# A change to a kernel

A Trainium2 kernel in raw Bass. Each change is traced through the code before it is run; then its result is given, and at the end why.

## The inputs

From the reference program:

~~~python
kernel_name = 'mk_adaln_attn_ffn_d1_seqx_r8_3fd736'
~~~

The reference program's inputs, by name, type and shape:

~~~text
x: float32 [4, 256, 256]
cond_2048: float32 [4, 256]
L0_cond_W_ih: float32 [256, 768]
L0_cond_W_hh: float32 [256, 768]
L0_cond_b_ih: float32 [768]
L0_cond_b_hh: float32 [768]
L0_attn_Wq: float32 [256, 2048]
L0_attn_bq: float32 [2048]
L0_attn_Wk: float32 [256, 2048]
L0_attn_bk: float32 [2048]
L0_attn_Wv: float32 [256, 2048]
L0_attn_bv: float32 [2048]
L0_attn_Wo: float32 [2048, 256]
L0_attn_bo: float32 [256]
L0_cond2_W_emb: float32 [256, 512]
L0_cond2_b_emb: float32 [512]
L0_cond2_g_norm: float32 [256]
L0_cond2_W_qkv: float32 [256, 768]
L0_cond2_g_q: float32 [16]
L0_cond2_g_k: float32 [16]
L0_cond2_W_out: float32 [256, 256]
L0_ffn_gate_w: float32 [16, 256]
L0_ffn_expert_gate_up: float32 [16, 352, 256]
L0_ffn_expert_down: float32 [16, 256, 176]
L0_ffn_shared_gate_up: float32 [1408, 256]
L0_ffn_shared_down: float32 [256, 704]
L0_ffn_shared_gate_vec: float32 [1, 256]
~~~

## The kernel

This version passes the check below. Parts that the changes do not touch are left out, as marked.

~~~python
from contextlib import ExitStack
import numpy as np
import concourse.bass as bass
from concourse import mybir
P = 128
F32 = mybir.dt.float32
F32R = mybir.dt.float32r
BF16 = mybir.dt.bfloat16
ACT = mybir.ActivationFunctionType
ALU = mybir.AluOpType
AX = mybir.AxisListType
B, T, D = 4, 256, 256
J = D // P
NT = B * T
TILES = NT // P
HALF = 512
H2, DH2 = 16, 16
TC = T // P
E, TOPK, INTER, SHARED = 16, 4, 176, 704
HID = E * INTER + SHARED
NCH = -(-HID // P)
H1, DH1 = 16, 128
QB = T // H1
LEADING = 2 * QB
BLOCKS = 1
U = BLOCKS * QB
class Count:
    def __init__(self, sem):
        self.sem, self.n = sem, 0
    def inc(self, instruction, by=1):
# ... lines 31 to 41 left out
def ahead(nc, stack, tag, shapes, sems, place=None):
    tensors = cut(place, shapes.values()) if place is not None else [
        stack.enter_context(nc.sbuf_tensor(f"{n}_{tag}", s, F32)) for n, s in shapes.items()]
    held = dict(zip(shapes, tensors))
    for name in sems:
        held[name] = stack.enter_context(nc.semaphore(f"{name}_{tag}"))
    return held
def gru_block(nc, dram, wq, gruT, QT, load_ahead):
    with ExitStack() as ctx:
        def sb(name, shape, dt=F32):
            return ctx.enter_context(nc.sbuf_tensor(name, shape, dt))
        def sem(name):
            return ctx.enter_context(nc.semaphore(name))
        xT, wih, whh, *whh_rest = cut(QT[:].rearrange("p h b t c -> p (h b t c)"),
                                      [[P, J, NT]] + 4 * [[P, J, 3 * D]])
        whh_part = sb("whh_part", [P, 3, J, 3 * D], BF16)
        bias_ih = sb("bias_ih", [P, 6])
# ... lines 59 to 73 left out
        bank = [ctx.enter_context(nc.psum_tensor(f"gb{i}", [P, HALF], F32)) for i in range(7)]
        R, Z, N = bank[4:7]
# ... lines 76 to 84 left out
        def high(ap):
            return ap.bitcast(BF16)[:, 1::2]
        def part(par, q):
            return hs[:, par, q, 1::2]
        def part_high(par, q):
            return hs[:, par, q, :].bitcast(BF16)[:, 3::4]
        block = ctx.enter_context(nc.Block())
        @block.sync
        def _(sp):
            sp.dma_start(xT[:, :, 0:HALF], dram["xT"][:, :, 0:HALF]).then_inc(loaded["x0"], 16)
            sp.dma_start(wih, dram["wih"]).then_inc(loaded["wih"], 16)
            sp.dma_start(xT[:, :, HALF:NT], dram["xT"][:, :, HALF:NT]).then_inc(loaded["x1"], 16)
            sp.dma_start(whh, dram["whh"]).then_inc(loaded["whh"], 16)
            for dst, name in ((bias_ih, "bias_ih"), (bias_hh, "bias_hh"), (condT, "condT"),
                              (ident, "ident")):
                sp.dma_start(dst[:], dram[name]).then_inc(loaded["small"], 16)
            sp.dma_start(wq, dram["wq"]).then_inc(loaded["wq"], 16)
            load_ahead(sp)
        @block.tensor
        def _(pe):
            pe.wait_ge(loaded["x0"], 16)
            pe.wait_ge(loaded["wih"], 16)
            for n in range(12):
# ... lines 108 to 112 left out
                for j in range(J):
                    mm = pe.matmul(bank[n % 4][:], wih[:, j, m * P:(m + 1) * P],
                                   xT[:, j, half * HALF:(half + 1) * HALF],
                                   start=(j == 0), stop=(j == J - 1))
                mm.then_inc(gi_psum, 1)
# ... lines 118 to 164 left out
        def _(act):
            act.wait_ge(bias_ready, 1)
            for n in range(12):
                m, half = n % 6, n // 6
                gate, mi = m // 2, m % 2
                act.wait_ge(gi_psum, n + 1)
                c0 = gate * 8 + mi * B + half * 2
                out = gates[0][:, :, c0:c0 + 2].rearrange("p t b -> p b t")
                bias = bias_g[:, m:m + 1] if gate < 2 else bias_ih[:, m:m + 1]
                nc.scalar.activation(out, bank[n % 4][:].rearrange("p (b t) -> p b t", b=2),
                                     ACT.Identity, bias=bias).then_inc(gi_sbuf, 1)
            def query(place, c, n):
                act.wait_ge(q_psum, n + 1)
                dst = QT[:, bass.ds(place, 1)].rearrange("p o b t c -> p (o b) t c")
                nc.scalar.activation(dst[:, :, :, c],
                                     bank[(c + 1) % 2][:, 0:B * QB].rearrange("p (b t) -> p b t", b=B),
                                     ACT.Identity, bias=wq[:, c, J * P:J * P + 1]) \
                                         .then_inc(q_read, 1)
            with act.Fori(0, T // U) as i:
                for k in range(U):
                    t = i * U + k
                    act.wait_ge(r_sum_ready, t + 1)
                    nc.scalar.activation(r_scan[:, 3::4], r_sum[:], ACT.Sigmoid) \
                        .then_inc(scan_in, 1)
                    act.wait_ge(z_sum_ready, t + 2)
                    nc.scalar.activation(z_gate[:], z_sum[:], ACT.Sigmoid).then_inc(z_ready, 1)
                    nc.scalar.activation(u_scan[:, 1::2], z_sum[:], ACT.Sigmoid, scale=-1.0)
                    act.wait_ge(npre_ready, t + 2)
                    nc.scalar.activation(nv_scan[:, 0::2], t_scan[:, 3::4],
                                         ACT.Tanh).then_inc(hin_ready, 1)
                    blk = i * BLOCKS + k // QB
                    query(blk + (k % QB > 0), (k - 1) % H1, blk * H1 + k % QB)
        @block.vector
        def _(dve):
# ... lines 199 to 244 left out
            with dve.Fori(0, T // U) as i:
                for k in range(U):
# ... lines 247 to 268 left out
                    nc.vector.tensor_tensor(part(nxt, 2), part(nxt, 1), part_high(nxt, 1),
                                            ALU.subtract).then_inc(h_ready, 1)
        @block.gpsimd
        def _(pool):
            nc.gpsimd.memset(gruT[:, :, :, 0:LEADING], 0.0).then_inc(h_stored, 1)
            pool.wait_ge(loaded["whh"], 16)
            for q, src in enumerate((whh, *whh_rest)):
                if q:
                    pool.wait_ge(whh_split, q)
                nc.gpsimd.tensor_copy(whh_part[:, q].rearrange("p j n -> p (j n)"),
                                      high(src.rearrange("p j n -> p (j n)"))) \
                                          .then_inc(whh_ready, 1)
            with pool.Fori(0, T // U) as i:
                for k in range(U):
                    t, nxt = i * U + k, 1 - k % 2
                    pool.wait_ge(h_new, t + 1)
                    nc.gpsimd.tensor_copy(
                        gruT[:, :, :, bass.ds(t + LEADING, 1)].rearrange("p j b o -> p (j b o)"),
                        part(nxt, 0)).then_inc(h_stored, 1)
# ... lines 288 to 299 left out
def attention_block(nc, dram, held, wq, gruT, QT, x1, load_ahead):
    scale = float(DH1) ** -0.5
    units = H1 * B
    with ExitStack() as ctx:
        def sb(name, shape, dt=F32):
            return ctx.enter_context(nc.sbuf_tensor(name, shape, dt))
        def sem(name):
            return ctx.enter_context(nc.semaphore(name))
# ... lines 308 to 331 left out
        acc = [ctx.enter_context(nc.psum_tensor(f"acc{i}", [P, HALF], F32)) for i in range(B)]
        S = [ctx.enter_context(nc.psum_tensor(f"S{i}", [P, HALF], F32)) for i in range(2)]
        TB = ctx.enter_context(nc.psum_tensor("TB", [P, HALF], F32))
        OB = ctx.enter_context(nc.psum_tensor("OB", [P, HALF], F32))
        const_in, x_in = held["const_in"], held["x_in"]
        wkv_in, wo_in = (held["wkv_in0"], held["wkv_in1"]), (held["wo_in0"], held["wo_in1"])
        q_psum, q_read = sem("q_psum_a"), sem("q_read_a")
        ones_ready, zeros_ready, g_hi_ready, g_lo_ready = (sem(n) for n in (
            "ones_ready", "zeros_ready_a", "g_hi_ready", "g_lo_ready"))
        wk_hi_written, wk_split, wo_hi_written, wo_split = (sem(n) for n in (
# ... lines 342 to 357 left out
        def _(sp):
            sp.wait_ge(q_read, H1 + 1)
            load_ahead(sp)
            def loads(i, h, par, last):
                if last:
                    return
                sp.wait_ge(op_done, 4 * h + 2)
                sp.dma_start(wo[:, 1 - par], dram["wo"][bass.ds(h + 1, 1)]
                             .rearrange("o p n -> (o p) n")).then_inc(wo_in[1 - par], 16)
                if isinstance(h, int) and h + 2 >= H1:
                    return
                sp.wait_ge(k_ready, 4 * h + 4)
                sp.wait_ge(v_psum, 4 * h + 4)
                sp.dma_start(wkv[:, par], dram["wkv"][bass.ds(h + 2, 1)]
                             .rearrange("o p n -> (o p) n")).then_inc(wkv_in[par], 16)
            heads(sp, loads)
        @block.tensor
        def _(pe):
# ... lines 376 to 441 left out
            pe.wait_ge(g_lo_ready, B)
            pe.wait_ge(zeros_ready, 5)
            def head(i, h, par, last):
                for b in range(B):
# ... lines 446 to 483 left out
        def _(act):
            def key(par, b, bank, n):
                act.wait_ge(k_psum, n + 1)
                nc.scalar.activation(kh[:, par, b, :], bank[:, 0:T], ACT.Identity,
                                     bias=wkv[:, par, 2 * J * P:2 * J * P + 1]).then_inc(k_ready, 1)
            def exps(n, par):
                act.wait_ge(nmax_ready, n + 1)
                for tc in range(TC):
                    c = slice(tc * P, (2 * tc + 1) * P)
                    a = nc.scalar.activation(probs[:, par, c], logits[:, par, c], ACT.Exp,
                                             bias=nmax[:, par, tc:tc + 1],
                                             accum_out=rsum[:, par, tc:tc + 1])
                a.then_inc(exp_done, 1)
            for b in range(B):
                nc.scalar.activation(g_hi[:, :, b, :], gruT[:, :, b, LEADING:],
                                     ACT.Copy).then_inc(g_hi_ready, 1)
            for b in range(B):
                key(0, b, (OB, S[1])[b % 2], b)
                for n in left_after[b]:
                    place, c = H1 + (n > 0), (n - 1) % H1
                    act.wait_ge(q_psum, n + 1)
                    nc.scalar.activation(QT[:, place, :, :, c],
                                         acc[n % B][:, 0:B * QB].rearrange("p (b t) -> p b t", b=B),
                                         ACT.Identity,
                                         bias=wq[:, c, J * P:J * P + 1]).then_inc(q_read, 1)
            exps(0, 0)
            def head(i, h, par, last):
                for b in range(B):
                    u = h * 4 + b
                    if not (last and b == B - 1):
                        if isinstance(h, int) or b > 0:
                            act.wait_ge(t_psum, u)
                        exps(u + 1, (b + 1) % 2)
                    if not last:
                        key(1 - par, b, S[b % 2], u + 4)
                    if b == 0:
                        act.wait_ge(wo_in[par], 16 * i + 16)
                    act.wait_ge(op_done, u + 2)
                    act.wait_ge(o_psum, u + 1)
                    nc.scalar.activation(oT_hi[:], OB[:, 0:T], ACT.Identity,
                                         bias=wo[:, par, D:D + 1]).then_inc(oT_hi_ready, 1)
            heads(act, head)
        @block.vector
        def _(dve):
            nc.vector.memset(ones[:], 1.0).then_inc(ones_ready, 1)
            nc.vector.memset(waiter[:], 0.0).then_inc(oT_ready, 1)
            nc.vector.memset(zeros[:], 0.0).then_inc(zeros_ready, 1)
            dve.wait_ge(zeros_ready, 1)
            for dst in (wo_hi[:, 1, :], wo_lo[:, 1, :], oT_hi[:], oT_lo[:]):
                nc.vector.tensor_copy(dst, zeros[:]).then_inc(zeros_ready, 1)
            for b in range(B):
                dve.wait_ge(g_hi_ready, b + 1)
                nc.vector.tensor_tensor(g_lo[:, :, b, :], gruT[:, :, b, LEADING:],
                                        g_hi[:, :, b, :].bitcast(F32),
                                        ALU.subtract).then_inc(g_lo_ready, 1)
            def value(par, b, n, bank):
                dve.wait_ge(v_psum, n + 1)
                nc.vector.tensor_copy(vh[:, par, b, :], bank[:, 0:TC * DH1]).then_inc(v_ready, 1)
            def maxima(n, par, bank):
                dve.wait_ge(s_psum, n + 1)
                nc.vector.memset(waiter[:], 0.0)
                for tc in range(TC):
                    c = slice(tc * P, (2 * tc + 1) * P)
                    a = nc.vector.tensor_tensor_reduce(
                        out=logits[:, par, c], in0=bank[:, c], in1=mask[:, c], scale=scale,
                        scalar=-3.0e38, op0=ALU.add, op1=ALU.max, accum_out=rmax[:, par, tc:tc + 1])
                a.then_inc(max_ready, 1)
                dve.wait_ge(max_ready, n + 1)
                nc.vector.tensor_scalar(nmax[:, par, :], rmax[:, par, :], -1.0, None,
                                        ALU.mult).then_inc(nmax_ready, 1)
            def inverse(n, par):
                dve.wait_ge(exp_done, n + 1)
                nc.vector.reciprocal(rinv[:, par, :], rsum[:, par, :]).then_inc(rinv_ready, 1)
            for b in range(B):
                value(0, b, b, (TB, S[0])[b % 2])
            maxima(0, 0, S[0])
            inverse(0, 0)
            def head(i, h, par, last):
                for b in range(B):
                    u = h * 4 + b
                    nxt = (b + 1) % 2
                    if not (last and b == B - 1):
                        maxima(u + 1, nxt, S[nxt])
                    dve.wait_ge(t_psum, u + 1)
                    nc.vector.tensor_copy(probsT[:], TB[:, 0:3 * P]).then_inc(pT_ready, 1)
                    if not (last and b == B - 1):
                        inverse(u + 1, nxt)
                    dve.wait_ge(oT_hi_ready, u + 1)
                    nc.vector.memset(waiter_o[:], 0.0)
                    nc.vector.scalar_tensor_tensor(out=oT_lo[:], in0=OB[:, 0:T],
                                                   scalar=wo[:, par, D:D + 1],
                                                   in1=oT_hi[:].bitcast(F32), op0=ALU.add,
                                                   op1=ALU.subtract).then_inc(oT_ready, 1)
                    if not last:
                        value(1 - par, b, u + 4, TB)
            heads(dve, head)
            dve.wait_ge(x_in, 16)
            dve.wait_ge(op_done, units + 2)
            for b in range(B):
                nc.vector.tensor_tensor(x1[:, 2 * b:2 * b + 2, :].rearrange("p a d -> p (a d)"),
                                        acc[b][:], x1[:, 2 * b:2 * b + 2, :]
                                        .rearrange("p a d -> p (a d)"), ALU.add) \
                                            .then_inc(x1_ready, 1)
        @block.gpsimd
        def _(pool):
            def query(h, par):
                if isinstance(h, int):
                    src = QT[:, h + 2].rearrange("p b r c -> p b (r c)")
                else:
                    src = QT[:, bass.ds(h + 2, 1)].rearrange("p o b r c -> p (o b) (r c)")
                nc.gpsimd.tensor_copy(qh[:, par], src).then_inc(qh_ready, 1)
            def weights(n, par):
                pool.wait_ge(rinv_ready, n + 1)
                for tc in range(TC):
                    c = slice(tc * P, (2 * tc + 1) * P)
                    a = nc.gpsimd.tensor_tensor(
                        probs[:, par, c], probs[:, par, c],
                        rinv[:, par, tc:tc + 1].to_broadcast([P, (tc + 1) * P]), ALU.mult)
                a.then_inc(p_ready, 1)
            def split(raw, hi, lo, loaded, count, written, n, done):
                pool.wait_ge(loaded, count)
                nc.gpsimd.tensor_tensor(waiter_p[:], raw[0:1, 0:1], raw[0:1, 0:1], ALU.add)
                nc.gpsimd.tensor_copy(hi, raw).then_inc(written, 1)
                pool.wait_ge(written, n)
                nc.gpsimd.tensor_tensor(lo, raw, hi.bitcast(F32), ALU.subtract).then_inc(done, 1)
            def split_key(par, count, n):
                split(wkv[:, par, 0:J * P], wk_hi[:, par, :], wk_lo[:, par, :], wkv_in[par], count,
                      wk_hi_written, n, wk_split)
            def split_out(par, count, n):
                split(wo[:, par, 0:D], wo_hi[:, par, :], wo_lo[:, par, :], wo_in[par], count,
                      wo_hi_written, n, wo_split)
            query(0, 0)
            split_out(0, 16, 1)
            split_key(1, 16, 1)
            weights(0, 0)
            def head(i, h, par, last):
                for b in range(B):
                    u = h * 4 + b
                    if b == 0 and not last:
                        pool.wait_ge(s_psum, u + 1)
                        query(h + 1, 1 - par)
                    if b == 2 and not isinstance(h, int):
                        split_key(par, 16 * i + 32, h + 2)
                    if b == 3 and not last:
                        split_out(1 - par, 16 * (i + par) + 16, h + 2)
                    if not (last and b == B - 1):
                        weights(u + 1, (b + 1) % 2)
            heads(pool, head)
ADALN_LOADS = ("wemb", "bemb", "gnorm", "condT", "wqkv", "gqk", "wout", "ident", "parity")
# ... lines 633 to 640 left out
def adaln_block(nc, dram, held, x1, yT, load_ahead):
    eps, scale = 1e-6, float(DH2) ** -0.5
    PAIRS = TILES * H2 // 2
    RUN = 2 * TC + 1
    LEAD, PPT = 3, H2 // 2
    with ExitStack() as ctx:
        def sb(name, shape, dt=F32):
            return ctx.enter_context(nc.sbuf_tensor(name, shape, dt))
        def sem(name):
            return ctx.enter_context(nc.semaphore(name))
# ... lines 651 to 659 left out
        xn = sb("xn", [P, TILES, D])
        xnT = sb("xnT", [P, J, NT])
        qk = sb("qk", [P, TILES, 2 * D])
        sq = sb("sq", [P, 2, 2 * D])
# ... lines 664 to 666 left out
        v = sb("v", [P, TILES, H2 // 2, 2, 2, DH2])
        qT_hi, qT_lo = (sb(f"qT_{part}", [P, J, NT], F32R) for part in ("hi", "lo"))
        kT_hi, kT_lo = (sb(f"kT_{part}", [P, J, B, 2, T], F32R) for part in ("hi", "lo"))
        mx = sb("mx", [P, 4, 2])
# ... lines 671 to 673 left out
        probs = sb("probs2", [P, 4, 2, T])
        pT = sb("pT", [P, 4, HALF])
        oT = sb("oT2", [P, J, NT])
        bk = [ctx.enter_context(nc.psum_tensor(f"cb{i}", [P, HALF], F32)) for i in range(8)]
        w_in = held["w_in"]
# ... lines 679 to 695 left out
        def tile_cols(i):
            return slice(i * P, (i + 1) * P)
        @block.sync
        def _(sp):
            load_ahead(sp)
        @block.tensor
        def _(pe):
# ... lines 703 to 791 left out
            for n in range(4):
                m, half = n % 2, n // 2
                pe.wait_ge(ot_done, PAIRS // 8 * (half + 1))
                for j in range(J):
                    mm = pe.matmul(bk[4 + n][:], wout[:, j, m * P:(m + 1) * P],
                                   oT[:, j, half * HALF:(half + 1) * HALF],
                                   start=(j == 0), stop=(j == J - 1))
                mm.then_inc(y_psum, 1)
# ... lines 800 to 809 left out
        def _(act):
            act.wait_ge(emb_psum, 1)
            for m in range(4):
                nc.scalar.activation(emb[:, m, :], bk[7][:, m * B:(m + 1) * B], ACT.Identity,
                                     bias=bemb[:, m:m + 1]).then_inc(emb_act, 1)
            act.wait_ge(ss_ready, TILES + 1)
            nc.scalar.activation(rms[:], ss[:], ACT.Sqrt, bias=epst[:],
                                 scale=1.0 / D).then_inc(rms_ready, 1)
            act.wait_ge(gain_ready, 2)
            for n in range(B * J):
                b, j = n // J, n % J
                act.wait_ge(xt_psum, n + 1)
                nc.scalar.activation(xnT[:, j, b * T:(b + 1) * T], bk[n % 4][:, 0:T], ACT.Identity,
                                     bias=emb[:, J + j, b:b + 1],
                                     scale=gain[:, j, b:b + 1]).then_inc(xt_done, 1)
            for step in range(TILES + RUN):
                if step >= RUN and (step - RUN) % TC == 0:
                    b = (step - RUN) // TC
                    for j in range(J):
                        act.wait_ge(t_psum, 2 * J * b + j + 1)
                        nc.scalar.activation(qT_hi[:, j, b * T:(b + 1) * T], bk[j][:, 0:T],
                                             ACT.Copy).then_inc(tq_hi, 1)
                    for j in range(J):
                        act.wait_ge(t_psum, 2 * J * b + J + j + 1)
                        for e in range(2):
                            a = nc.scalar.activation(kT_hi[:, j, b, e, :], bk[J + j][:, 0:T],
                                                     ACT.Identity, scale=parity[:, e:e + 1])
                        a.then_inc(tk_hi, 1)
                if step < TILES:
                    act.wait_ge(qk_psum, step + 1)
                    nc.scalar.activation(qk[:, step, :], bk[4 + step % 2][:],
                                         ACT.Copy).then_inc(qk_done, 1)
                if step % TC == 0 and 0 < step <= TILES:
                    rows = slice(step - TC, step)
                    act.wait_ge(ss2_ready, step)
                    nc.scalar.activation(rms2[:, rows, :], ss2[:, rows, :], ACT.Sqrt, bias=epst[:],
                                         scale=1.0 / DH2).then_inc(rms2_ready, 1)
            for n in range(PAIRS + LEAD):
                if n >= LEAD and (n - LEAD) % 2:
                    transposed(act, n - LEAD)
                if n >= PAIRS:
                    continue
                act.wait_ge(nmx_ready, n + 1)
                if n >= 4:
                    act.wait_ge(tr_psum, n - 3)
                for e in range(2):
                    h = n % PPT * 2 + e
                    a = nc.scalar.activation(probs[:, n % 4, e, :], bk[n % 4][:, e * T:(e + 1) * T],
                                             ACT.Exp, bias=nmx[:, n % 4, e:e + 1], scale=scale,
                                             accum_out=rsum[:, n // PPT, h:h + 1])
                a.then_inc(exp_done, 1)
        @block.vector
        def _(dve):
            nc.vector.memset(epst[:], eps).then_inc(ss_ready, 1)
            for i in range(TILES):
                nc.vector.tensor_tensor_reduce(out=xn[:, i, :], in0=x1[:, i, :], in1=x1[:, i, :],
                                               scale=1.0, scalar=0.0, op0=ALU.mult, op1=ALU.add,
                                               accum_out=ss[:, i:i + 1]).then_inc(ss_ready, 1)
            dve.wait_ge(emb_act, 4)
            nc.vector.tensor_scalar(gain[:].rearrange("p j b -> p (j b)"),
                                    emb[:, 0:J, :].rearrange("p j b -> p (j b)"), 1.0, None,
                                    ALU.add).then_inc(gain_ready, 1)
            dve.wait_ge(gain_ready, 1)
            for j in range(J):
                a = nc.vector.tensor_scalar(gain[:, j, :], gain[:, j, :], gnorm[:, j:j + 1], None,
                                            ALU.mult)
            a.then_inc(gain_ready, 1)
            dve.wait_ge(rms_ready, 1)
            nc.vector.reciprocal(rstd[:], rms[:]).then_inc(rstd_ready, 1)
            dve.wait_ge(rstd_ready, 1)
            for i in range(TILES):
                nc.vector.tensor_scalar(xn[:, i, :], x1[:, i, :], rstd[:, i:i + 1], None,
                                        ALU.mult).then_inc(xn_ready, 1)
            dve.wait_ge(v_zero, 1)
            for step in range(TILES + RUN):
                if step >= RUN and (step - RUN) % TC == 0:
                    b = (step - RUN) // TC
                    for j in range(J):
                        cols = slice(b * T, (b + 1) * T)
                        dve.wait_ge(tq_hi, J * b + j + 1)
                        nc.vector.tensor_tensor(qT_lo[:, j, cols], bk[j][:, 0:T],
                                                qT_hi[:, j, cols].bitcast(F32),
                                                ALU.subtract).then_inc(tq_done, 1)
                    for j in range(J):
                        dve.wait_ge(tk_hi, J * b + j + 1)
                        for e in range(2):
                            a = nc.vector.scalar_tensor_tensor(
                                out=kT_lo[:, j, b, e, :], in0=bk[J + j][:, 0:T],
                                scalar=parity[:, e:e + 1], in1=kT_hi[:, j, b, e, :].bitcast(F32),
                                op0=ALU.mult, op1=ALU.subtract)
                        a.then_inc(tk_done, 1)
                i = step
                if step < TILES:
                    dve.wait_ge(v_psum, i + 1)
                    src = bk[6 + i % 2][:, 0:D].rearrange("p (n z d) -> p n z d", z=2, d=DH2)
                    for e in range(2):
                        a = nc.vector.tensor_copy(v[:, i, :, e, e, :], src[:, :, e, :])
                    a.then_inc(v_done, 1)
                normalised = step % TC == 0 and 0 < step <= TILES
                if normalised:
                    b, rows = step // TC - 1, slice(step - TC, step)
                    dve.wait_ge(rms2_ready, b + 1)
                    nc.vector.reciprocal(rstd2[:, rows, :], rms2[:, rows, :]) \
                        .then_inc(rstd2_ready, 1)
                if step < TILES:
                    dve.wait_ge(sq_ready, i + 1)
                    nc.vector.tensor_reduce(ss2[:, i, :],
                                            sq[:, i % 2].rearrange("p (h d) -> p h d", d=DH2),
                                            AX.X, ALU.add).then_inc(ss2_ready, 1)
                if normalised:
                    dve.wait_ge(rstd2_ready, b + 1)
                    i = b * TC
                    q3 = qk[:, i].rearrange("p (h d) -> p h d", d=DH2)
                    nc.vector.tensor_tensor(q3, q3, rstd2[:, i, :].unsqueeze(2)
                                            .to_broadcast([P, 32, DH2]),
                                            ALU.mult).then_inc(qn_part, 1)
                    dve.wait_ge(qn_part, b + 1)
                    nc.vector.tensor_tensor(qk[:, i], qk[:, i], gqk[:], ALU.mult) \
                        .then_inc(qn_dve, 1)
            def maxima(n):
                dve.wait_ge(sc_psum, n + 1)
                nc.vector.tensor_reduce(mx[:, n % 4, :], bk[n % 4][:].rearrange("p (e t) -> p e t", e=2),
                                        AX.X, ALU.max).then_inc(mx_ready, 1)
                dve.wait_ge(mx_ready, n + 1)
                nc.vector.tensor_scalar(nmx[:, n % 4, :], mx[:, n % 4, :], -scale, None,
                                        ALU.mult).then_inc(nmx_ready, 1)
            def out_rows(g):
                dve.wait_ge(pv_done, 4 * (g + 1))
                nc.vector.tensor_copy(oT[:, g % J, tile_cols(g // J)],
                                      bk[6 + g % 2][:, 0:P]).then_inc(ot_done, 1)
            def inverse(n):
                dve.wait_ge(exp_done, n + 1)
                heads = slice(n % PPT * 2, n % PPT * 2 + 2)
                nc.vector.reciprocal(rinv[:, n // PPT, heads],
                                     rsum[:, n // PPT, heads]).then_inc(rinv_ready, 1)
            for n in range(LEAD):
                maxima(n)
                if n:
                    inverse(n - 1)
            for n in range(PAIRS + 1):
                if n % 2 == 1:
                    transposed(dve, n - 1)
                if n + LEAD < PAIRS:
                    maxima(n + LEAD)
                if n + LEAD - 1 < PAIRS:
                    inverse(n + LEAD - 1)
                if n % 4 == 2 and n > 4:
                    out_rows(n // 4 - 1)
            out_rows(PAIRS // 4 - 1)
            for n in range(4):
                m, half = n % 2, n // 2
                dve.wait_ge(y_psum, n + 1)
                nc.vector.tensor_tensor(yT[:, m, half * HALF:(half + 1) * HALF], bk[4 + n][:],
                                        oT[:, m, half * HALF:(half + 1) * HALF],
                                        ALU.add).then_inc(y_done, 1)
        @block.gpsimd
        def _(pool):
            nc.gpsimd.memset(v[:], 0.0).then_inc(v_zero, 1)
            for step in range(TILES + 1):
                i = step
                if step < TILES:
                    pool.wait_ge(qk_done, i + 1)
                    if i >= 2:
                        pool.wait_ge(ss2_ready, i - 1)
                    nc.gpsimd.tensor_tensor(sq[:, i % 2], qk[:, i], qk[:, i],
                                            ALU.mult).then_inc(sq_ready, 1)
                if step % TC == 0 and step > 0:
                    b, i = step // TC - 1, step - 1
                    pool.wait_ge(rstd2_ready, b + 1)
                    q3 = qk[:, i].rearrange("p (h d) -> p h d", d=DH2)
                    nc.gpsimd.tensor_tensor(q3, q3, rstd2[:, i, :].unsqueeze(2)
                                            .to_broadcast([P, 32, DH2]),
                                            ALU.mult).then_inc(qn_part_pool, 1)
                    pool.wait_ge(qn_part_pool, b + 1)
                    nc.gpsimd.tensor_tensor(qk[:, i], qk[:, i], gqk[:], ALU.mult) \
                        .then_inc(qn_pool, 1)
            for n in range(PAIRS):
                pool.wait_ge(rinv_ready, n + 1)
                heads = slice(n % PPT * 2, n % PPT * 2 + 2)
                nc.gpsimd.tensor_tensor(probs[:, n % 4], probs[:, n % 4],
                                        rinv[:, n // PPT, heads].unsqueeze(2).to_broadcast([P, 2, T]),
                                        ALU.mult).then_inc(norm_done, 1)
def ffn_buffers(nc, stack):
    return ahead(nc, stack, "ffn", {"gw": [P, J, E + 1], "ident": [P, P], "wf": [P, 2, 7 * P]},
                 ("w_in", "wf_in0", "wf_in1"))
def ffn_loads(sp, dram, a):
    sp.dma_start(a["gw"][:], dram["gw"]).then_inc(a["w_in"], 16)
    sp.dma_start(a["ident"][:], dram["ident"]).then_inc(a["w_in"], 16)
    sp.dma_start(a["wf"][:, 0], dram["wf"][0]).then_inc(a["wf_in0"], 16)
    sp.dma_start(a["wf"][:, 1], dram["wf"][1]).then_inc(a["wf_in1"], 16)
def ffn_block(nc, dram, held, x1, yT, out):
    R17 = E + 1
    PAD = 4
    LO = 32
    with ExitStack() as ctx:
        def sb(name, shape, dt=F32):
            return ctx.enter_context(nc.sbuf_tensor(name, shape, dt))
        def sem(name):
            return ctx.enter_context(nc.semaphore(name))
        gw, ident = held["gw"], held["ident"]
        wf = held["wf"]
        w_hi = sb("w_hi", [P, 2, 6 * P], F32R)
        w_lo = sb("w_lo", [P, 2, 6 * P], F32R)
        select = sb("select", [2 * LO, 2, P], F32R)
        y_hi = sb("y_hi", [P, J, NT], F32R)
        y_lo = sb("y_lo", [P, J, NT], F32R)
        lg = sb("lg", [P, TILES, R17])
        mx = sb("mxr", [P, TILES])
        ex = sb("ex", [P, TILES, E])
        pr = sb("pr", [P, TILES, E + PAD])
        den = sb("den", [P, TILES])
        rden = sb("rden", [P, TILES])
        top = sb("top", [P, TILES, 8])
        rep = sb("rep", [P, TILES, E + PAD])
        cw = sb("cw", [P, TILES, R17])
        es = sb("es", [P, TILES])
        cw_hi = sb("cw_hi", [P, TILES, R17], F32R)
        cw_parts = sb("cw_parts", [P, TILES, 2 * LO])
        cwT = sb("cwT", [2 * LO, NT], F32R)
        act_g = sb("act_g", [P, 2, HALF])
        prod = sb("prod", [P, 2, HALF])
        hT = sb("hT", [P, 2, HALF])
        h_hi = sb("h_hi", [P, 2, HALF], F32R)
        h_lo = sb("h_lo", [P, 2, HALF], F32R)
        outT = sb("outT", [P, J, NT])
        waiter = sb("waiter_f", [1, 1])
        fin = sb("fin", [P, TILES, D])
        acc = [ctx.enter_context(nc.psum_tensor(f"fa{i}", [P, HALF], F32)) for i in range(4)]
        GB, UB, CB, XB = [ctx.enter_context(nc.psum_tensor(f"fb{i}", [P, HALF], F32))
                          for i in range(4)]
        w_in, wf_in = held["w_in"], (held["wf_in0"], held["wf_in1"])
        y_hi_ready, y_lo_ready = sem("y_hi_ready"), sem("y_lo_ready")
        lg_psum, chain, exps, cw_ready, ct_psum, ct_done, es_done = (sem(n) for n in (
            "lg_psum", "chain", "exps", "cw_ready", "ct_psum", "ct_done", "es_done"))
        gu_ready, zeros_ready, d_ready, d_done = (sem(n) for n in (
            "gu_ready", "zeros_ready", "d_ready", "d_done"))
        hi_written, d_hi_written = sem("hi_written"), sem("d_hi_written")
        g_psum, u_psum, c_psum = (sem(n) for n in ("g_psum", "u_psum", "c_psum"))
        g_act, prod_ready, h_made, hi_ready, lo_ready = (sem(n) for n in (
            "g_act", "prod_ready", "h_made", "hi_ready", "lo_ready"))
        out_read = [sem(f"out_read{hf}") for hf in range(2)]
        t_psum, fin_ready, stored = (sem(n) for n in (
            "t_psum3", "fin_ready", "stored"))
        block = ctx.enter_context(nc.Block())
        halves = [slice(0, HALF), slice(HALF, NT)]
        @block.sync
        def _(sp):
            with sp.Fori(0, NCH // 2 - 1) as i:
                for par in range(2):
                    sp.wait_ge(d_ready, i * 2 + par + 1)
                    sp.dma_start(wf[:, par], dram["wf"][bass.ds(i * 2 + 2 + par, 1)]
                                 .rearrange("o p n -> (o p) n")).then_inc(wf_in[par], 16)
            out_rows = out.rearrange("(i p) d -> p i d", p=P)
            for a in range(4):
                sp.wait_ge(fin_ready, a + 1)
                sp.dma_start(out_rows[:, 2 * a:2 * a + 2, :],
                             fin[:, 2 * a:2 * a + 2, :]).then_inc(stored, 16)
            sp.wait_ge(stored, 64)
        @block.tensor
        def _(pe):
            pe.wait_ge(w_in, 32)
            for i in range(TILES):
                for j in range(J):
                    mm = pe.matmul(XB[:, i * R17:(i + 1) * R17], yT[:, j, i * P:(i + 1) * P],
                                   gw[:, j, :], start=(j == 0), stop=(j == J - 1))
            mm.then_inc(lg_psum, 1)
            pe.wait_ge(cw_ready, 2)
            for i in range(TILES):
                mm = pe.matmul((GB, UB)[i // 4][0:2 * LO, (i % 4) * P:(i % 4 + 1) * P],
                               cw_parts[:, i, :], ident[:], start=True, stop=True)
            mm.then_inc(ct_psum, 1)
            pe.wait_ge(zeros_ready, 3)
            pe.wait_ge(lo_ready, 1)
            for a in range(4):
                mm = pe.matmul(acc[a][:], w_hi[:, 1, 4 * P:5 * P], h_hi[:, 1, :], start=True,
                               stop=False, skip_group_check=True)
            mm.then_inc(d_done, 1)
            pe.wait_ge(ct_done, 2)
            pe.wait_ge(y_lo_ready, 2)
            def product(dst, par, c0, hf, ready):
                n = 0
                for j in range(J):
                    cols = slice((c0 + j) * P, (c0 + j + 1) * P)
                    for w, y in ((w_hi, y_hi), (w_hi, y_lo), (w_lo, y_hi)):
                        mm = pe.matmul(dst[:], w[:, par, cols], y[:, j, halves[hf]],
                                       start=(n == 0), stop=(n == 3 * J - 1))
                        n += 1
                return mm.then_inc(ready, 1)
            def summed(par, hf):
                for m in range(J):
                    cols = slice((4 + m) * P, (5 + m) * P)
                    for w, h in ((w_hi, h_hi), (w_lo, h_hi), (w_hi, h_lo)):
                        mm = pe.matmul(acc[2 * m + hf][:], w[:, par, cols], h[:, hf, :],
                                       start=False, stop=False, skip_group_check=True)
                mm.then_inc(d_done, 1)
            with pe.Fori(0, NCH // 2) as i:
                for k in range(4):
                    par, hf, u = k // 2, k % 2, i * 4 + k
                    if hf == 0:
                        pe.wait_ge(gu_ready, i * 2 + par + 1)
                    pe.wait_ge(g_act, u + 1)
                    product(GB, par, 0, hf, g_psum)
                    pe.wait_ge(prod_ready, u + 1)
                    product(UB, par, J, hf, u_psum)
                    pe.wait_ge(h_made, u + 1)
                    pe.matmul(CB[:], select[:, par, :], cwT[:, halves[hf]],
                              start=True, stop=True).then_inc(c_psum, 1)
                    pe.wait_ge(lo_ready, u + 1)
                    if hf == 1:
                        pe.wait_ge(d_ready, i * 2 + par + 1)
                    summed((k - 1) % 4 // 2, (k - 1) % 2)
            pe.wait_ge(lo_ready, 2 * NCH + 1)
            summed(1, 1)
            for n in range(4):
                pe.wait_ge(out_read[n // 2], J)
                for k in range(4):
                    i, m = 2 * n + k // 2, k % 2
                    mm = pe.transpose((GB, UB, CB, XB)[n][:, k * P:(k + 1) * P],
                                      outT[:, m, i * P:(i + 1) * P], ident[:])
                mm.then_inc(t_psum, 1)
        @block.scalar
        def _(act):
            for hf in range(2):
                nc.scalar.activation(y_hi[:, :, halves[hf]], yT[:, :, halves[hf]],
                                     ACT.Copy).then_inc(y_hi_ready, 1)
            act.wait_ge(chain, 4)
            nc.scalar.activation(ex[:].rearrange("p i e -> p (i e)"),
                                 ex[:].rearrange("p i e -> p (i e)"), ACT.Exp).then_inc(exps, 1)
            nc.scalar.activation(es[:], lg[:, :, E], ACT.Exp, scale=-1.0).then_inc(es_done, 1)
            with act.Fori(0, NCH // 2) as i:
                for k in range(4):
                    u = i * 4 + k
                    act.wait_ge(g_psum, u + 1)
                    act.wait_ge(prod_ready, u + 1)
                    nc.scalar.activation(act_g[:, k % 2, :], GB[:], ACT.Silu).then_inc(g_act, 1)
                    act.wait_ge(h_made, u + 2)
                    act.wait_ge(d_done, u + 2)
                    nc.scalar.activation(h_hi[:, k % 2, :], hT[:, k % 2, :],
                                         ACT.Copy).then_inc(hi_ready, 1)
            act.wait_ge(d_done, 2 * NCH + 3)
            for m in range(J):
                nc.scalar.activation(outT[:, m, 0:HALF], acc[2 * m][:],
                                     ACT.Copy).then_inc(out_read[0], 1)
        @block.vector
        def _(dve):
            def link(a, n):
                a.then_inc(chain, 1)
                dve.wait_ge(chain, n)
            nc.vector.memset(mx[:], 0.0).then_inc(chain, 1)
            nc.vector.memset(den[:], 0.0).then_inc(prod_ready, 1)
            nc.vector.memset(rden[:], 0.0).then_inc(d_done, 1)
            dve.wait_ge(lg_psum, 1)
            link(nc.vector.tensor_copy(lg[:].rearrange("p i e -> p (i e)"),
                                       XB[:, 0:TILES * R17]), 2)
            link(nc.vector.tensor_reduce(mx[:], lg[:, :, 0:E], AX.X, ALU.max), 3)
            link(nc.vector.tensor_tensor(ex[:], lg[:, :, 0:E],
                                         mx[:].unsqueeze(2).to_broadcast([P, TILES, E]),
                                         ALU.subtract), 4)
            link(nc.vector.memset(pr[:], -1.0), 5)
            dve.wait_ge(exps, 1)
            link(nc.vector.tensor_reduce(den[:], ex[:], AX.X, ALU.add), 6)
            link(nc.vector.reciprocal(rden[:], den[:]), 7)
            link(nc.vector.tensor_tensor(pr[:, :, 0:E], ex[:],
                                         rden[:].unsqueeze(2).to_broadcast([P, TILES, E]),
                                         ALU.mult), 8)
            for i in range(TILES):
                a = nc.vector.max(top[:, i, :], pr[:, i, 0:E])
            link(a, 9)
            link(nc.vector.memset(top[:, :, TOPK:8], -1.0), 10)
            for i in range(TILES):
                a = nc.vector.match_replace(rep[:, i, :], top[:, i, :], pr[:, i, :], -2.0)
            link(a, 11)
            link(nc.vector.tensor_reduce(den[:], top[:, :, 0:TOPK], AX.X, ALU.add), 12)
            link(nc.vector.reciprocal(rden[:], den[:]), 13)
            link(nc.vector.scalar_tensor_tensor(out=cw[:, :, 0:E], in0=rep[:, :, 0:E], scalar=0.0,
                                                in1=pr[:, :, 0:E], op0=ALU.is_lt, op1=ALU.mult), 14)
            nc.vector.tensor_tensor(cw[:, :, 0:E], cw[:, :, 0:E],
                                    rden[:].unsqueeze(2).to_broadcast([P, TILES, E]),
                                    ALU.mult).then_inc(cw_ready, 1)
            dve.wait_ge(es_done, 1)
            link(nc.vector.tensor_scalar(es[:], es[:], 1.0, None, ALU.add), 15)
            link(nc.vector.reciprocal(cw[:, :, E], es[:]), 16)
            dve.wait_ge(cw_ready, 1)
            link(nc.vector.tensor_copy(cw_hi[:], cw[:]), 17)
            dve.wait_ge(g_act, 1)
            nc.vector.tensor_copy(cw_parts[:, :, 0:R17], cw_hi[:].bitcast(F32)).then_inc(chain, 1)
            nc.vector.tensor_tensor(cw_parts[:, :, LO:LO + R17], cw[:], cw_hi[:].bitcast(F32),
                                    ALU.subtract).then_inc(cw_ready, 1)
            for hf in range(2):
                dve.wait_ge(y_hi_ready, hf + 1)
                nc.vector.tensor_tensor(y_lo[:, :, halves[hf]], yT[:, :, halves[hf]],
                                        y_hi[:, :, halves[hf]].bitcast(F32),
                                        ALU.subtract).then_inc(y_lo_ready, 1)
            dve.wait_ge(ct_psum, 1)
            nc.vector.tensor_copy(cwT[:, 0:HALF], GB[0:2 * LO, :]).then_inc(ct_done, 1)
            nc.vector.tensor_copy(cwT[:, HALF:NT], UB[0:2 * LO, :]).then_inc(ct_done, 1)
            with dve.Fori(0, NCH // 2) as i:
                for k in range(4):
                    u = i * 4 + k
                    dve.wait_ge(g_act, u + 2)
                    dve.wait_ge(u_psum, u + 1)
                    nc.vector.tensor_tensor(prod[:, k % 2, :], UB[:], act_g[:, k % 2, :],
                                            ALU.mult).then_inc(prod_ready, 1)
                    dve.wait_ge(prod_ready, u + 2)
                    dve.wait_ge(c_psum, u + 1)
                    nc.vector.tensor_tensor(hT[:, k % 2, :], CB[:], prod[:, k % 2, :],
                                            ALU.mult).then_inc(h_made, 1)
                    dve.wait_ge(hi_ready, u + 1)
                    nc.vector.tensor_tensor(h_lo[:, k % 2, :], hT[:, k % 2, :],
                                            h_hi[:, k % 2, :].bitcast(F32),
                                            ALU.subtract).then_inc(lo_ready, 1)
            dve.wait_ge(d_done, 2 * NCH + 3)
            for m in range(J):
                nc.vector.tensor_copy(outT[:, m, HALF:NT], acc[2 * m + 1][:]) \
                    .then_inc(out_read[1], 1)
            for n in range(4):
                dve.wait_ge(t_psum, n + 1)
                nc.vector.tensor_tensor(fin[:, 2 * n:2 * n + 2, :].rearrange("p i d -> p (i d)"),
                                        (GB, UB, CB, XB)[n][:],
                                        x1[:, 2 * n:2 * n + 2, :].rearrange("p i d -> p (i d)"),
                                        ALU.add).then_inc(fin_ready, 1)
        @block.gpsimd
        def _(pool):
            nc.gpsimd.memset(cw_parts[:], 0.0).then_inc(g_act, 1)
            nc.gpsimd.memset(hT[:, 1, :], 0.0).then_inc(h_made, 1)
            pool.wait_ge(h_made, 1)
            nc.gpsimd.tensor_copy(h_hi[:, 1, :], hT[:, 1, :]).then_inc(zeros_ready, 1)
            nc.gpsimd.tensor_copy(h_lo[:, 1, :], hT[:, 1, :]).then_inc(lo_ready, 1)
            nc.gpsimd.tensor_copy(w_hi[:, 1, 4 * P:6 * P], hT[:, 1, 0:D]).then_inc(zeros_ready, 1)
            nc.gpsimd.tensor_copy(w_lo[:, 1, 4 * P:6 * P], hT[:, 1, 0:D]).then_inc(zeros_ready, 1)
            with pool.Fori(0, NCH // 2) as i:
                for par in range(2):
                    c = i * 2 + par
                    pool.wait_ge(wf_in[par], 16 * i + 16)
                    pool.wait_ge(d_done, c * 2 + 1)
                    nc.gpsimd.tensor_tensor(waiter[:], wf[0:1, par, 0:1], wf[0:1, par, 0:1], ALU.add)
                    for cols, written, ready in ((slice(0, 4 * P), hi_written, gu_ready),
                                                 (slice(4 * P, 6 * P), d_hi_written, d_ready)):
                        nc.gpsimd.tensor_copy(w_hi[:, par, cols], wf[:, par, cols]) \
                            .then_inc(written, 1)
                        if ready is gu_ready:
                            nc.gpsimd.tensor_copy(select[:, par, :], wf[0:2 * LO, par, 6 * P:7 * P])
                        pool.wait_ge(written, c + 1)
                        nc.gpsimd.tensor_tensor(w_lo[:, par, cols], wf[:, par, cols],
                                                w_hi[:, par, cols].bitcast(F32),
                                                ALU.subtract).then_inc(ready, 1)
def program(nc, dram, out):
    with ExitStack() as late:
        def sb(stack, name, shape):
            return stack.enter_context(nc.sbuf_tensor(name, shape, F32))
        x1 = sb(late, "x1", [P, TILES, D])
        shared = sb(late, "shared", [P, H1 * (J * P + 1)])
        wq = shared[:].rearrange("p (h n) -> p h n", h=H1)
        adaln = adaln_buffers(nc, late, shared)
        with ExitStack() as early:
            gruT = sb(early, "gruT", [P, J, B, LEADING + T])
            QT = sb(early, "QT", [P, 2 + H1, B, QB, H1])
            attn = attention_buffers(nc, early)
            gru_block(nc, dram, wq, gruT, QT, lambda sp: attention_loads(sp, dram, attn, x1))
            attention_block(nc, dram, attn, wq, gruT, QT, x1,
                            lambda sp: adaln_loads(sp, dram, adaln))
        yT = sb(late, "yT", [P, J, NT])
        ffn = ffn_buffers(nc, late)
        adaln_block(nc, dram, adaln, x1, yT, lambda sp: ffn_loads(sp, dram, ffn))
        ffn_block(nc, dram, ffn, x1, yT, out)
def laid_out(x, cond_2048, L0_cond_W_ih, L0_cond_W_hh, L0_cond_b_ih, L0_cond_b_hh, **w):
    def rows_in(a):
        return np.ascontiguousarray(a.reshape(J, P, -1).transpose(1, 0, 2))
    def cols(a):
        return np.ascontiguousarray(a.reshape(-1, P).T)
    def heads_of(w):
        return w.reshape(J, P, H1, DH1).transpose(2, 1, 0, 3).reshape(H1, P, J * DH1)
    tri = np.where(np.tri(P, dtype=bool), 0.0, -1e30).astype(np.float32)
    d = {
        "wq": np.concatenate([heads_of(w["L0_attn_Wq"]), w["L0_attn_bq"].reshape(H1, P, 1)], 2)
        .transpose(1, 0, 2),
        "wkv": np.concatenate([heads_of(w["L0_attn_Wk"]), heads_of(w["L0_attn_Wv"]),
                               w["L0_attn_bk"].reshape(H1, P, 1)], 2),
        "wo": np.concatenate([w["L0_attn_Wo"].reshape(H1, P, D),
                              w["L0_attn_bv"].reshape(H1, P, 1)], 2),
        "bo": w["L0_attn_bo"].reshape(1, D),
        "mask": np.concatenate([tri, np.zeros((P, P), np.float32), tri], 1),
        "xr": np.ascontiguousarray(x.reshape(TILES, P, D).transpose(1, 0, 2)),
        "xT": rows_in(x.reshape(NT, D).T),
        "wih": rows_in(L0_cond_W_ih), "whh": rows_in(L0_cond_W_hh),
        "bias_ih": cols(L0_cond_b_ih), "bias_hh": cols(L0_cond_b_hh),
        "condT": rows_in(cond_2048.T), "ident": np.eye(P, dtype=np.float32),
    }
    def hidden(gu, shared):
        a = np.concatenate([gu.reshape(E * INTER, D), shared])
        return np.concatenate([a, np.zeros((NCH * P - HID, D), a.dtype)])
    def in_chunks(a):
        return a.reshape(NCH, P, J, P).transpose(0, 3, 2, 1).reshape(NCH, P, J * P)
    gu, sgu = w["L0_ffn_expert_gate_up"], w["L0_ffn_shared_gate_up"]
    down = hidden(w["L0_ffn_expert_down"].transpose(0, 2, 1), w["L0_ffn_shared_down"].T)
    owner = np.minimum(np.arange(NCH * P) // INTER, E)
    owner[HID:] = -1
    rows = np.where(np.arange(P) < 64, np.arange(P) % 32, P)
    select = (owner[None, :] == rows[:, None]).astype(np.float32)
    d.update({
        "wemb": rows_in(w["L0_cond2_W_emb"]), "bemb": cols(w["L0_cond2_b_emb"]),
        "gnorm": cols(w["L0_cond2_g_norm"]), "wqkv": rows_in(w["L0_cond2_W_qkv"]),
        "gqk": np.broadcast_to(np.concatenate([np.tile(w["L0_cond2_g_q"], H2),
                                               np.tile(w["L0_cond2_g_k"], H2)]), (P, 2 * D)),
        "wout": rows_in(w["L0_cond2_W_out"]),
        "parity": (np.arange(P)[:, None] // DH2 % 2 == np.arange(2)).astype(np.float32),
        "gw": rows_in(np.concatenate([w["L0_ffn_gate_w"], w["L0_ffn_shared_gate_vec"]]).T),
        "wf": np.concatenate([in_chunks(hidden(gu[:, :INTER], sgu[:SHARED])),
                              in_chunks(hidden(gu[:, INTER:], sgu[SHARED:])),
                              down.reshape(NCH, P, D),
                              select.reshape(P, NCH, P).transpose(1, 0, 2)], 2),
    })
    return {k: np.ascontiguousarray(a) for k, a in d.items()}
def kernel(**inputs):
    import concourse.bacc as bacc
    from concourse.bass_utils import run_bass_kernel_spmd
    arrays = laid_out(**{k: np.asarray(v) for k, v in inputs.items()})
    nc = bacc.Bacc("TRN2", target_bir_lowering=False, num_devices=1)
    dram = {n: nc.dram_tensor(f"in_{n}", a.shape, F32, kind="ExternalInput").ap()
            for n, a in arrays.items()}
    out = nc.dram_tensor("out", [NT, D], F32, kind="ExternalOutput").ap()
    program(nc, dram, out)
    result = run_bass_kernel_spmd(nc, [{f"in_{n}": a for n, a in arrays.items()}], core_ids=[0])
    return result.results[0]["out"].reshape(B, T, D)
~~~

## The check

Each version is built for the chip and then run in the instruction-level simulator with its race detector on. The run must end, and the outputs must be finite and agree with the reference within bounds. A version can fail by a data race, a semaphore race, a deadlock, NaN or inf, wrong values, a read of memory that it has not written, or a refusal by the build. The simulator fills memory that was never written with NaN and refuses most reads of bytes that still belong to an earlier tile.

## Change 1, to the kernel above

~~~diff
--- before.py
+++ after.py
@@ -1010,7 +1010,7 @@
         wf = held["wf"]
         w_hi = sb("w_hi", [P, 2, 6 * P], F32R)
         w_lo = sb("w_lo", [P, 2, 6 * P], F32R)
-        select = sb("select", [2 * LO, 2, P], F32R)
+        select = sb("select", [P, 2, P], F32R)
         y_hi = sb("y_hi", [P, J, NT], F32R)
         y_lo = sb("y_lo", [P, J, NT], F32R)
         lg = sb("lg", [P, TILES, R17])
@@ -1025,7 +1025,7 @@
         es = sb("es", [P, TILES])
         cw_hi = sb("cw_hi", [P, TILES, R17], F32R)
         cw_parts = sb("cw_parts", [P, TILES, 2 * LO])
-        cwT = sb("cwT", [2 * LO, NT], F32R)
+        cwT = sb("cwT", [P, NT], F32R)
         act_g = sb("act_g", [P, 2, HALF])
         prod = sb("prod", [P, 2, HALF])
         hT = sb("hT", [P, 2, HALF])
@@ -1078,7 +1078,7 @@
                 mm = pe.matmul((GB, UB)[i // 4][0:2 * LO, (i % 4) * P:(i % 4 + 1) * P],
                                cw_parts[:, i, :], ident[:], start=True, stop=True)
             mm.then_inc(ct_psum, 1)
-            pe.wait_ge(zeros_ready, 3)
+            pe.wait_ge(zeros_ready, 4)
             pe.wait_ge(lo_ready, 1)
             for a in range(4):
                 mm = pe.matmul(acc[a][:], w_hi[:, 1, 4 * P:5 * P], h_hi[:, 1, :], start=True,
@@ -1155,6 +1155,7 @@
             def link(a, n):
                 a.then_inc(chain, 1)
                 dve.wait_ge(chain, n)
+            nc.vector.memset(cwT[2 * LO:P, :].bitcast(F32), 0.0).then_inc(zeros_ready, 1)
             nc.vector.memset(mx[:], 0.0).then_inc(chain, 1)
             nc.vector.memset(den[:], 0.0).then_inc(prod_ready, 1)
             nc.vector.memset(rden[:], 0.0).then_inc(d_done, 1)
@@ -1201,8 +1202,8 @@
                                         y_hi[:, :, halves[hf]].bitcast(F32),
                                         ALU.subtract).then_inc(y_lo_ready, 1)
             dve.wait_ge(ct_psum, 1)
-            nc.vector.tensor_copy(cwT[:, 0:HALF], GB[0:2 * LO, :]).then_inc(ct_done, 1)
-            nc.vector.tensor_copy(cwT[:, HALF:NT], UB[0:2 * LO, :]).then_inc(ct_done, 1)
+            nc.vector.tensor_copy(cwT[0:2 * LO, 0:HALF], GB[0:2 * LO, :]).then_inc(ct_done, 1)
+            nc.vector.tensor_copy(cwT[0:2 * LO, HALF:NT], UB[0:2 * LO, :]).then_inc(ct_done, 1)
             with dve.Fori(0, NCH // 2) as i:
                 for k in range(4):
                     u = i * 4 + k
@@ -1248,7 +1249,7 @@
                         nc.gpsimd.tensor_copy(w_hi[:, par, cols], wf[:, par, cols]) \
                             .then_inc(written, 1)
                         if ready is gu_ready:
-                            nc.gpsimd.tensor_copy(select[:, par, :], wf[0:2 * LO, par, 6 * P:7 * P])
+                            nc.gpsimd.tensor_copy(select[:, par, :], wf[:, par, 6 * P:7 * P])
                         pool.wait_ge(written, c + 1)
                         nc.gpsimd.tensor_tensor(w_lo[:, par, cols], wf[:, par, cols],
                                                 w_hi[:, par, cols].bitcast(F32),
~~~

### Trace

1. The diff, hunk by hunk.
   - `select` grows from `[2 * LO, 2, P]` (64 partitions) to `[P, 2, P]`, F32R.
   - `cwT` grows from `[2 * LO, NT]` to `[P, NT]`, F32R.
   - PE: the wait on `zeros_ready` goes from 3 to 4.
   - DVE: a new first instruction, `memset(cwT[2 * LO:P, :].bitcast(F32), 0.0)`, increments `zeros_ready`.
   - DVE: the two copies out of GB and UB now name `cwT[0:2 * LO, ...]`.
   - Pool: the `select` copy now takes all 128 partitions of `wf[:, par, 6 * P:7 * P]`.

2. Space. Per partition, `select` holds 2*128*4 = 1024 bytes and `cwT` holds 1024*4 = 4096 bytes, before and after. Only the partition count changes, and an SBUF allocation reserves its bytes on all 128 partitions whatever the first dimension is. No later address moves on this account.

3. What do `select` rows 64 to 127 hold? `wf` is `[P, 2, 7 * P]`, and whole `[P, 7P]` slices arrive by `dram["wf"][0]`, `[1]`, and the loop's loads, so the rows exist. In `laid_out`, `rows = np.where(np.arange(P) < 64, np.arange(P) % 32, P)` gives 128 for rows 64 and up. `owner` is at most 16, or -1 for padding, so the comparison is false and the rows are 0.0. The contraction over the added rows therefore contributes 0 times `cwT`, which is 0 if `cwT` is finite there.

4. Who writes `cwT` rows 64 to 127? Only the new memset: 64 partitions starting at 64, with 1024 elements each. The copies keep rows 0 to 63, matching `GB[0:2 * LO, :]` and `UB[0:2 * LO, :]`; both sides are [64, 512]. Every row that PE reads in `cwT[:, halves[hf]]` has a writer.

5. Is the memset ordered before the matmul? Increments of `zeros_ready` in this block are one from DVE's memset and three from Pool (the copies to `h_hi`, `w_hi` and `w_lo`), totalling 4. PE's single printed wait now asks for 4. With all four required, no subset meets it, in whatever order DVE and Pool finish. The wait stands before `pe.Fori`, so it precedes the first `select`/`cwT` matmul. A semaphore race is closed by the total equalling the threshold.

6. Could the new wait hang? The memset is DVE's first instruction and waits on nothing. Pool's copies wait only on `h_made` 1, which Pool itself supplies. PE reaches the wait after `ct_psum`, which needs `cw_ready` 2. DVE gets there through `chain`, `exps`, `es_done` and `g_act` 1, where `g_act` comes from Pool's `cw_parts` memset. None of those depends on PE passing `zeros_ready`. `chain` counts are untouched because the new memset increments a different semaphore: mx gives 1, and the first `link` still waits for 2. No cycle appears.

7. The Pool copy and its consumers. For c = 0: wait on `wf_in[0]` 16, `d_done` 1, copy `w_hi`, copy `select[:, 0]`, wait `hi_written` 1, then the `w_lo` subtraction increments `gu_ready` to 1. The Trainium skill's GPSIMD page says each core serves its own 16 partitions, starts the next instruction after its own share, and that completion covers all eight cores. The `w_lo` instruction spans 128 partitions, so cores 4 to 7, newly writing `select`, finish that share before their share of `w_lo`. PE waits `gu_ready >= i * 2 + par + 1` before use.

8. Reuse of `select`. At c = 2, Pool waits `d_done` 5. That counter has one from DVE's `rden` memset, one from PE's opening matmuls, then one per `summed`. Value 5 needs three `summed` calls, so PE has reached the one at k = 2, issued after the `CB` matmuls for u = 0, 1 and 2. Both readers of `select[:, 0]` (u = 0 and 1) are before it, and PE matmuls complete in program order. At the last pair, c = 34 needs 69 and c = 35 needs 71; the same two-chunk spacing holds. Widening the rows leaves this intact.

9. Matmul shape. `select[:, par, :]` is [128, 128] and `cwT[:, halves[hf]]` is [128, 512]; the output `CB` is [128, 512], one full bank. Both contraction sides have 128 partitions from partition 0, so the shapes are legal.

10. The memset's operand. `cwT` is F32R and feeds an F32R matmul. The new write goes through `.bitcast(F32)`, so the instruction's output dtype is plain F32. Does the kernel write any other F32R matmul operand that way? The printed writers of `y_hi`, `h_hi`, `h_lo`, `w_hi`, `w_lo`, `qT_hi`, `kT_lo`, `oT_lo` and `select` all output F32R. `.bitcast(F32)` appears on them only on inputs of subtractions and copies.

11. How are zeros put there elsewhere? Attention writes `memset(zeros[:], 0.0)`, waits, then does four `tensor_copy(dst, zeros[:])` into `wo_hi`, `wo_lo`, `oT_hi` and `oT_lo`. The FFN block memsets `hT[:, 1, :]` (F32), waits, then copies to `h_hi`, `h_lo`, `w_hi` and `w_lo`. `cw_parts`, which is memset directly, stays F32 and is used in an F32 matmul. The code pays an extra buffer and wait every time so that an F32R operand gets its zeros through an F32R-typed output. This points to a builder requirement that an F32R matmul's operand be produced as F32R. The new memset is the one producer of `cwT` that is not. The Trainium skill does not state this rule, so the point is inferred from the code's pattern. The value 0.0 itself is exact in either format, so no numerical fault follows.

12. Weighing. Ordering, counts, coverage, shapes and space all close: by the wait of 4, by `gu_ready`, and by the zero rows of `select`. The riskiest new access is the F32-typed memset into an F32R matmul operand, which nothing printed supports and which the surrounding code consistently avoids. If a fault occurs, it should be at build, before any run. If the builder accepts that write, the version should give the right values. The forecast is a refusal by the build, with sizeable doubt.

Verdict before the run: the build refuses it (chance of passing: 42 in 100).

### Result

The version passed the check. It also gave the right result on a Trainium2 chip.

## Why change 1 passed

A near version failed with a data race:

~~~text
RaceCondition: Serialization hazard (Pool instruction with Q7 core 4 writing SBUF partitions 64-79 then Pool instruction with Q7 core 0 writing SBUF partitions 64-79): the earlier instruction is Pool instruction #584 and engine Pool is only synchronized with Pool instructions through #583 when the current instruction issues; two Q7 cores both reading, or both writing, the same 16 SBUF partitions at the same time can corrupt data and hang the Pool engine (seen on trn2 hardware). Make the Pool engine wait for the earlier instruction's completion before it issues the current one.
Earlier instruction:
[cut]
~~~

From that version to this one:

~~~diff
--- before.py
+++ after.py
@@ -1156,4 +1156,5 @@
                 a.then_inc(chain, 1)
                 dve.wait_ge(chain, n)
+            nc.vector.memset(cwT[2 * LO:P, :].bitcast(F32), 0.0).then_inc(zeros_ready, 1)
             nc.vector.memset(mx[:], 0.0).then_inc(chain, 1)
             nc.vector.memset(den[:], 0.0).then_inc(prod_ready, 1)
@@ -1232,5 +1233,4 @@
         def _(pool):
             nc.gpsimd.memset(cw_parts[:], 0.0).then_inc(g_act, 1)
-            nc.gpsimd.memset(cwT[2 * LO:P, :].bitcast(F32), 0.0).then_inc(zeros_ready, 1)
             nc.gpsimd.memset(hT[:, 1, :], 0.0).then_inc(h_made, 1)
             pool.wait_ge(h_made, 1)
~~~

The riskiest part of the edit is which engine zeroes `cwT[2 * LO:P, :]`, an operand that starts at partition 64. This version puts that memset on DVE, before the `mx` memset.

In the near version the same memset stood on Pool, between `memset(cw_parts[:], 0.0)` and `memset(hT[:, 1, :], 0.0)`, with no wait on either side. Cores are counted from an operand's start partition, so core 4 writes partitions 64-79 of `cw_parts` while core 0 writes partitions 64-79 of `cwT`. The race message gives exactly that pair of cores. The printed part is cut before it shows the instructions. The `cwT` memset is the only Pool operand in that `ffn_block` that starts at partition 64, and the `cw_parts` memset is the Pool write just before it. The deciding rule is from the message: two Q7 cores must not write the same 16 partitions at once. The GPSIMD page adds that consecutive Pool instructions are no barrier between cores.

With the memset on DVE, the printed Pool operands in `ffn_block` all start at partition 0, including the widened `select` copy, so each core keeps its own slice. PE is still covered: one increment from DVE and three from Pool make 4, and `pe.wait_ge(zeros_ready, 4)` needs all of them. The `select` rows 64 to 127 are zero because `rows` is 128 there, and they meet zeroed rows of `cwT`. The chip run also gave the right result.

The trace in hindsight. Steps 11 and 12 went wrong; what step 10 observes about the printed F32R writers holds. From the habit of zeroing F32R operands by `tensor_copy`, step 11 inferred "a builder requirement that an F32R matmul's operand be produced as F32R". No printed line or skill page states one, and this build accepted `memset(cwT[2 * LO:P, :].bitcast(F32), 0.0)`. Step 11's "extra buffer" each time is also false for `hT`, which the FFN uses anyway. Steps 3 to 9 had already closed values, order and shapes, which supported a pass.

Step 8 miscounts the end. `HID` is 16*176 + 704 = 3520, so `NCH` is 28 and the last chunks are c = 26 and 27, which wait for `d_done` 53 and 55, not c = 34 and 35 with 69 and 71. The spacing argument survives.

No step asked why the memset is on DVE. Step 7 mapped Pool cores for operands starting at 0, but an operand starting at 64 shifts the map, so the printed start `2 * LO` would have mattered had the memset stood on Pool.

To carry over. When a change adds a write to a partition range that does not start at 0, check which engine issues it: on Pool, count the Q7 cores from the operand's start partition and compare with the unwaited Pool neighbours. A coding habit alone does not prove a builder rule.
